# Rescheduling the last attention block, its layer norm and the final expert combine across the tensor, scalar, vector and Pool engines

A Trainium2 kernel in raw Bass, reviewed for correctness before it was run.

## The reference

~~~python
import numpy as np
import jax
import jax.numpy as jnp
def _softmax(x, axis=-1):
    return jax.nn.softmax(x, axis=axis)
def _gelu(x):
    return jax.nn.gelu(x, approximate=True)
def _silu(x):
    return jax.nn.silu(x)
def _sigmoid(x):
    return jax.nn.sigmoid(x)
def _layernorm(x, axis=-1, eps=1e-05):
    m = jnp.mean(x, axis=axis, keepdims=True)
    v = jnp.var(x, axis=axis, keepdims=True)
    return (x - m) / jnp.sqrt(v + eps)
def _scatter_add(tgt, idx, src, axis=0):
    return tgt.at[idx].add(src)
def _segment_sum(src, seg, n):
    return jax.ops.segment_sum(src, seg, n)
kernel_name = 'mk_seq_postln_d1_jaxref_r8_8e675a'
def setup_inputs(seed: int=0):
    np.random.seed(seed)
    _w = jnp.asarray
    def _L0_attn_setup():
        import jax, jax.numpy as jnp
        import numpy as np
        D_MODEL = 256
        N_HEADS = 16
        D_K = D_MODEL // N_HEADS
        EPS = 1e-06
        key = jax.random.key(seed)
        ks = jax.random.split(key, 9)
        s = 1.0 / np.sqrt(D_MODEL)
        return {'x': jax.random.normal(ks[0], (4, 512, D_MODEL), dtype=jnp.float32), 'Wq': jax.random.normal(ks[1], (D_MODEL, D_MODEL), dtype=jnp.float32) * s, 'bq': jnp.zeros((D_MODEL,), dtype=jnp.float32), 'Wk': jax.random.normal(ks[2], (D_MODEL, D_MODEL), dtype=jnp.float32) * s, 'bk': jnp.zeros((D_MODEL,), dtype=jnp.float32), 'Wv': jax.random.normal(ks[3], (D_MODEL, D_MODEL), dtype=jnp.float32) * s, 'bv': jnp.zeros((D_MODEL,), dtype=jnp.float32), 'Wo': jax.random.normal(ks[4], (D_MODEL, D_MODEL), dtype=jnp.float32) * s, 'bo': jnp.zeros((D_MODEL,), dtype=jnp.float32)}
    _L0_attn_in = _L0_attn_setup()
    def _L0_ffn_setup():
        import jax, jax.numpy as jnp
        import numpy as np
        H = 256
        E = 8
        TOPK = 2
        I_MOE = 128
        I_SH = 512
        def _silu_and_mul(gu):
            g, u = jnp.split(gu, 2, axis=-1)
            return jax.nn.silu(g) * u
        key = jax.random.key(seed)
        ks = jax.random.split(key, 6)
        s = lambda *sh: 1.0 / np.sqrt(sh[-2])
        hidden_states = jax.random.normal(ks[0], (2, 128, H), dtype=jnp.float32)
        w_gate = jax.random.normal(ks[1], (H, E), dtype=jnp.float32) * (1.0 / np.sqrt(H))
        w_gate_up = jax.random.normal(ks[2], (E, H, 2 * I_MOE), dtype=jnp.float32) * (1.0 / np.sqrt(H))
        w_down = jax.random.normal(ks[3], (E, I_MOE, H), dtype=jnp.float32) * (1.0 / np.sqrt(I_MOE))
        w_sh_gate_up = jax.random.normal(ks[4], (H, 2 * I_SH), dtype=jnp.float32) * (1.0 / np.sqrt(H))
        w_sh_down = jax.random.normal(ks[5], (I_SH, H), dtype=jnp.float32) * (1.0 / np.sqrt(I_SH))
        return {'hidden_states': hidden_states, 'w_gate': w_gate, 'w_gate_up': w_gate_up, 'w_down': w_down, 'w_sh_gate_up': w_sh_gate_up, 'w_sh_down': w_sh_down}
    _L0_ffn_in = _L0_ffn_setup()
    _d = {'L0_attn_x': _L0_attn_in['x'], 'L0_attn_Wq': _L0_attn_in['Wq'], 'L0_attn_bq': _L0_attn_in['bq'], 'L0_attn_Wk': _L0_attn_in['Wk'], 'L0_attn_bk': _L0_attn_in['bk'], 'L0_attn_Wv': _L0_attn_in['Wv'], 'L0_attn_bv': _L0_attn_in['bv'], 'L0_attn_Wo': _L0_attn_in['Wo'], 'L0_attn_bo': _L0_attn_in['bo'], 'L0_ffn_w_gate': _L0_ffn_in['w_gate'], 'L0_ffn_w_gate_up': _L0_ffn_in['w_gate_up'], 'L0_ffn_w_down': _L0_ffn_in['w_down'], 'L0_ffn_w_sh_gate_up': _L0_ffn_in['w_sh_gate_up'], 'L0_ffn_w_sh_down': _L0_ffn_in['w_sh_down']}
    _x0 = _d['L0_attn_x']
    _d['L0_attn_x'] = jax.random.normal(jax.random.fold_in(jax.random.key(seed), 1), (4, 512, 256), dtype=_x0.dtype)
    del _x0
    return _d
def reference(L0_attn_x, L0_attn_Wq, L0_attn_bq, L0_attn_Wk, L0_attn_bk, L0_attn_Wv, L0_attn_bv, L0_attn_Wo, L0_attn_bo, L0_ffn_w_gate, L0_ffn_w_gate_up, L0_ffn_w_down, L0_ffn_w_sh_gate_up, L0_ffn_w_sh_down):
    def _L0_attn_ref(x, Wq, bq, Wk, bk, Wv, bv, Wo, bo):
        import jax, jax.numpy as jnp
        import numpy as np
        D_MODEL = 256
        N_HEADS = 16
        D_K = D_MODEL // N_HEADS
        EPS = 1e-06
        b, n, _ = x.shape
        h, d = (N_HEADS, D_K)
        def proj(W, bias):
            y = jnp.einsum('bnm,dm->bnd', x, W) + bias
            return y.reshape(b, n, h, d).transpose(0, 2, 1, 3)
        Q = jax.nn.relu(proj(Wq, bq))
        K = jax.nn.relu(proj(Wk, bk))
        V = proj(Wv, bv)
        pos = jnp.arange(n, dtype=x.dtype)
        decay = jnp.exp(-pos / n)[None, None, :, None]
        Q = Q * decay
        K = K * decay
        KV = jnp.einsum('bhnd,bhne->bhde', K, V)
        Ksum = K.sum(axis=2)
        Z = 1.0 / (jnp.einsum('bhnd,bhd->bhn', Q, Ksum)[..., None] + EPS)
        out = jnp.einsum('bhnd,bhde->bhne', Q, KV) * Z
        out = out.transpose(0, 2, 1, 3).reshape(b, n, h * d)
        return jnp.einsum('bnm,dm->bnd', out, Wo) + bo
    def _L0_ffn_ref(hidden_states, w_gate, w_gate_up, w_down, w_sh_gate_up, w_sh_down):
        import jax, jax.numpy as jnp
        import numpy as np
        H = 256
        E = 8
        TOPK = 2
        I_MOE = 128
        I_SH = 512
        def _silu_and_mul(gu):
            g, u = jnp.split(gu, 2, axis=-1)
            return jax.nn.silu(g) * u
        orig_shape = hidden_states.shape
        x = hidden_states.reshape(-1, orig_shape[-1])
        router_logits = x @ w_gate
        probs = jax.nn.softmax(router_logits, axis=-1)
        topk_w, topk_ids = jax.lax.top_k(probs, TOPK)
        topk_w = topk_w / jnp.sum(topk_w, axis=-1, keepdims=True)
        combine = jnp.sum(topk_w[..., None] * jax.nn.one_hot(topk_ids, E, dtype=x.dtype), axis=1)
        gu = jnp.einsum('th,ehf->etf', x, w_gate_up)
        act = _silu_and_mul(gu)
        eo = jnp.einsum('eti,eih->eth', act, w_down)
        routed = jnp.einsum('te,eth->th', combine, eo)
        shared = _silu_and_mul(x @ w_sh_gate_up) @ w_sh_down
        return (routed + shared).reshape(orig_shape)
    x = L0_attn_x
    x = _layernorm(x + _L0_attn_ref(x, L0_attn_Wq, L0_attn_bq, L0_attn_Wk, L0_attn_bk, L0_attn_Wv, L0_attn_bv, L0_attn_Wo, L0_attn_bo), axis=-1)
    x = _layernorm(x + _L0_ffn_ref(x, L0_ffn_w_gate, L0_ffn_w_gate_up, L0_ffn_w_down, L0_ffn_w_sh_gate_up, L0_ffn_w_sh_down), axis=-1)
    return x
_drawn_inputs = setup_inputs
def setup_inputs(seed=0):
    import zlib
    import numpy as np
    out = dict(_drawn_inputs(seed))
    spreads = {'L0_attn_bq': (0.0, 0.339),
     'L0_attn_bk': (0.0, 0.394),
     'L0_attn_bv': (0.0, 0.1),
     'L0_attn_bo': (0.0, 0.1)}
    factors = {}
    for name, (base, spread) in spreads.items():
        noise = np.random.default_rng([zlib.crc32(name.encode()), seed]).standard_normal(out[name].shape)
        drawn = base * np.exp(spread * noise) if base else spread * noise
        out[name] = jnp.asarray(drawn.astype(out[name].dtype))
    for name, factor in factors.items():
        out[name] = (out[name] * factor).astype(out[name].dtype)
    return out
~~~

## The kernel before

This version passed the check below.

Parts that the change does not touch are left out, as marked.

~~~python
from contextlib import ExitStack
import numpy as np
import concourse.bass as bass
from concourse import mybir
F32 = mybir.dt.float32
F32R = mybir.dt.float32r
BF16 = mybir.dt.bfloat16
I32 = mybir.dt.int32
U32 = mybir.dt.uint32
ALU = mybir.AluOpType
ACT = mybir.ActivationFunctionType
AX = mybir.AxisListType
P = 128
NB, SEQ, D = 4, 512, 256
KD = D // P
NH, DH = 16, 16
HB = P // DH
NE, TOPK, IM, IS = 8, 2, 128, 512
CS = IS // P
TB = SEQ // P
T = NB * TB
TOK = NB * SEQ
NT = -(-((TOK * TOPK + NE * (P - 1)) // P) // 4) * 4
NSLOT = NT * P
EPS_ATT, EPS_LN = 1e-6, 1e-5
AW = KD * 2 * D + KD * D + KD * D
WKV, WQ, WO = 0, KD * 2 * D, KD * 2 * D + KD * D
SH_GU = 0
SH_DN = SH_GU + KD * 2 * IS
EX = SH_DN + CS * D
EX_W = KD * 2 * IM + D
FW = EX + NE * EX_W
CHUNK = 512
NCH = FW // CHUNK
TAG = 2
DT = D + TAG
FILLS = 5
TAG_LOADS = 4
UNIT = 2
RING = 4
WORDS = NT // RING + 1
WORD_TILES = RING + 2
NTW = (WORDS + 1) * RING
E_BITS = (NE - 1).bit_length()
C_ID, C_BLK = 0, P
C_HEAD = C_BLK + P
C_DEC = C_HEAD + HB
C_EPS = C_DEC + TB
C_IOTA = C_EPS + TB
C_TRI = C_IOTA + NE
C_TILE = C_TRI + P
C_TOK = C_TILE + NTW
C_FILL = C_TOK + T
NC_ = C_FILL + TAG
RSQRT_MAGIC = 0x5F3759DF
def build(nc, xT, x, watt, batt, bq, wffn, wgate, consts, out):
    x_scat = nc.dram_tensor("x_slots", [NSLOT, DT], F32).ap()
    y_scat = nc.dram_tensor("y_pairs", [2 * TOK, D], F32).ap()
    ctx = ExitStack()
    with ctx:
        def sb(name, shape, dt=F32):
            return ctx.enter_context(nc.sbuf_tensor(name, shape, dt))
        def sem(name):
            return ctx.enter_context(nc.semaphore(name))
# ... lines 65 to 132 left out
        PAIRS = len(pair)
# ... lines 134 to 137 left out
        bank = [ctx.enter_context(nc.psum_tensor(f"bank{i}", [P, 512], F32)) for i in range(8)]
        lg_bank = bank[7][:, 0:TB * NE]
        def x1t_bank(b, m):
            return bank[(4, 6)[m]] if b == NB - 1 else bank[2 + m]
        names = """b_cleared cst_in bias_in small_in watt_in0 watt_in1 watt_in2 res_in0 res_in1 res_in2 res_in3
            xt_in0 xt_in1 stage_in0 stage_in1 zero_in
            bf_ready bias_ready ones_ready kvw_split qw_split ow_split wf_split wf_staged_free
            xhi_ready xlo_ready kv_mm kv_out q_mm q_out kvp_mm kvm_out num_mm o_out ot_mm ot_hi_out ot_lo_out
            y_mm r_out x1_out x1t_mm x1f_out x1hi_out x1lo_out lg_mm lg_out
            hot_out rank_mm slots_out exp_in exp_out te_out scattered0 scattered1 scattered2 scattered3
            sgu_mm sg_out sh_out shh_out shl_out sdn_mm sres_out
            xt_e_mm xe_hi_out xe_lo_out egu_mm eg_out eh_out eht_mm he_hi_out he_lo_out ey_mm ey_out
            fill_made tags_out dst_out bn_out mom_out nw_out acc_out stat_out ln_out ln_last_out fin_out stored
            dve_chain pool_chain act_chain tail_norm""".split()
        S = {n: sem(n) for n in names}
        xg_in = [sem(f"xg_in{u}") for u in range(RING)]
        ey_st = [sem(f"ey_st{u}") for u in range(RING)]
        pair_in = [sem(f"pair_in{n}") for n in range(T // UNIT)]
        tag_in = [sem(f"tag_in{n}") for n in range(TAG_LOADS)]
        xt_in = [S["xt_in0"], S["xt_in1"]]
        stage_in = [S["stage_in0"], S["stage_in1"]]
        def rstd(v, link, h, fused):
            va, y, t, m = (nw[:, h, n, :] for n in range(4))
            link(v.tensor_scalar(va, mv[:, h, :, 1], EPS_LN, None, ALU.add))
            link(v.tensor_scalar(y.bitcast(I32), va.bitcast(I32), -0.5, float(RSQRT_MAGIC), ALU.mult, ALU.add))
# ... lines 163 to 178 left out
        def _(sp):
# ... lines 180 to 195 left out
            for i in range(NCH):
                if i < FILLS:
                    if i == 0:
                        sp.wait_ge(S["fill_made"], 1)
                    n = NT // FILLS
                    sp.dma_start(x_scat[i * n * P:(i + 1) * n * P, :].rearrange("(a p) d -> p a d", p=P),
# ... lines 202 to 212 left out
            for b in range(NB):
                sp.wait_ge(S[f"scattered{b}"], 16 * TOPK * TB)
            def load_tile(j, u, first=False):
                if not first:
                    sp.wait_ge(S["xt_e_mm"], j - RING + 1)
# ... lines 218 to 228 left out
            for n in range(T // UNIT):
                if n >= PAIRS:
                    sp.wait_ge(S["acc_out"], UNIT * (n - PAIRS + 1))
                rows = slice(2 * n * UNIT * P, 2 * (n + 1) * UNIT * P)
                sp.dma_start(pair[n % PAIRS].rearrange("p i j d -> p i (j d)"),
                             y_scat[rows, :].rearrange("(i p j) d -> p i (j d)", p=P, j=TOPK)).then_inc(pair_in[n], 16)
            for b in range(NB):
                sp.wait_ge(S["fin_out"], TB * (b + 1))
                sp.dma_start(out[b].rearrange("(t p) d -> p t d", p=P), x1[:, b * TB:(b + 1) * TB, 0:D]
                             ).then_inc(S["stored"], 16)
            sp.wait_ge(S["stored"], 16 * NB)
        @block.tensor
        def _(pe):
            mm = nc.tensor.matmul
            def split3(o, w_hi, w_lo, m_hi, m_lo, start, stop):
                mm(o, w_hi, m_hi, start=start, stop=False)
                mm(o, w_hi, m_lo, start=False, stop=False)
                return mm(o, w_lo, m_hi, start=False, stop=stop)
            def proj_kv(b, t):
                i = b * TB + t
                if t == 0:
# ... lines 250 to 260 left out
                if i == 0:
                    pe.wait_ge(S["ones_ready"], 2)
                    pe.wait_ge(S["bias_ready"], 1)
                mm(o, one_f[:, :], b_row[:, 0:2 * D], start=False, stop=True).then_inc(S["kv_mm"], 1)
            def proj_q(b):
                if b == 0:
                    pe.wait_ge(S["qw_split"], 2)
                for m in range(KD):
                    if b >= 1:
                        pe.wait_ge(S["q_out"], KD * (b - 1) + m + 1)
                    if b >= 3:
                        pe.wait_ge(S["x1f_out"], KD * (b - 3) + m + 1)
                    o = bank[2 + m][:, :]
                    for k in range(KD):
# ... lines 275 to 278 left out
            def k_t_v(b):
                pe.wait_ge(S["kv_out"], TB * (b + 1))
                if b >= 1:
                    pe.wait_ge(S["ot_hi_out"], KD * (b - 1) + 1)
                    pe.wait_ge(S["ot_lo_out"], KD * (b - 1) + 1)
                for m in range(KD):
                    o = bank[4][:, m * (P + 1):(m + 1) * (P + 1)]
# ... lines 286 to 288 left out
                last.then_inc(S["kvp_mm"], 1)
            def attend(b, ts):
                pe.wait_ge(S["kvm_out"], b + 1)
                pe.wait_ge(S["q_out"], KD * (b + 1))
                for t in ts:
# ... lines 294 to 301 left out
                    last.then_inc(S["num_mm"], 1)
            def o_transposed(b):
                if b >= 1:
                    pe.wait_ge(S["ot_lo_out"], KD * b)
                if b >= 2:
                    pe.wait_ge(S["lg_out"], b - 1)
# ... lines 308 to 312 left out
                last.then_inc(S["ot_mm"], 1)
            def proj_o(b):
                pe.wait_ge(S["ot_hi_out"], KD * (b + 1))
                pe.wait_ge(S["ot_lo_out"], KD * (b + 1))
                if b == 0:
                    pe.wait_ge(S["ow_split"], 2)
                for t in range(TB):
# ... lines 320 to 327 left out
                    last.then_inc(S["y_mm"], 1)
            def x1_transposed(b):
                pe.wait_ge(S["x1_out"], TB * (b + 1))
                if b < NB - 2:
                    pe.wait_ge(S["q_out"], KD * (b + 3))
# ... lines 333 to 337 left out
            def router(b):
                pe.wait_ge(S["x1f_out"], KD * (b + 1))
                pe.wait_ge(S["ot_lo_out"], KD * min(b + 2, NB))
                if b >= 1:
                    pe.wait_ge(S["lg_out"], b)
# ... lines 343 to 347 left out
            def ranks():
                pe.wait_ge(S["hot_out"], 1)
                o = bank[4][:, 0:(T + 1) * NE]
                mm(o[:, 0:T * NE], tri[:, :], hot_m[:, :], start=True, stop=False, skip_group_check=True)
                for s in range(1, T + 1):
                    last = mm(o[:, s * NE:], ones[:, :], hot_m[:, 0:(T + 1 - s) * NE], start=False, stop=(s == T),
                              skip_group_check=True)
                last.then_inc(S["rank_mm"], 1)
            def shared_gu(b, c, part=None):
                i = b * CS + c
                if c == 0:
                    pe.wait_ge(S["x1hi_out"], KD * (b + 1))
                    pe.wait_ge(S["x1lo_out"], KD * (b + 1))
                if i >= 2:
                    pe.wait_ge(S["sh_out"], i - 1)
                for g in range(2) if part is None else (part,):
                    o = bank[2 * (i % 2) + g][:, :]
# ... lines 365 to 370 left out
            def shared_dn(b):
                pe.wait_ge(S["shh_out"], CS * (b + 1))
                pe.wait_ge(S["shl_out"], CS * (b + 1))
                for t in range(TB):
                    if b >= 1:
                        pe.wait_ge(S["sres_out"], TB * (b - 1) + 2 * (t // 2) + 2)
                    o = bank[5 + t // 2][:, (t % 2) * D:(t % 2 + 1) * D]
                    for c in range(CS):
# ... lines 379 to 383 left out
            for t in range(TB):
                proj_kv(0, t)
            proj_q(0)
            pe.wait_ge(S["cst_in"], 16)
            pe.wait_ge(S["small_in"], 32)
            for b in range(NB):
                more = b + 1 < NB
                k_t_v(b)
                if more:
                    proj_kv(b + 1, 0)
                    proj_kv(b + 1, 1)
                else:
                    pe.wait_ge(S["kv_out"], T)
                    pe.wait_ge(S["wf_split"], 2 * (EX // CHUNK))
                    shared_gu(0, 0)
                attend(b, range(0, 2))
                if more:
                    proj_kv(b + 1, 2)
                    proj_kv(b + 1, 3)
                else:
                    x1_transposed(b - 1)
                attend(b, range(2, TB))
                if more:
                    proj_q(b + 1)
                o_transposed(b)
                if more and b >= 1:
                    x1_transposed(b - 1)
                if not more:
                    pe.wait_ge(S["x1f_out"], KD * (NB - 1))
                    shared_gu(0, 1)
                proj_o(b)
                if b >= 1:
                    router(b - 1)
            shared_gu(0, 2)
            x1_transposed(NB - 1)
            shared_gu(0, 3, part=0)
            router(NB - 1)
            shared_gu(0, 3, part=1)
            shared_gu(1, 0, part=0)
            pe.wait_ge(S["lg_out"], NB)
            pe.wait_ge(S["bf_ready"], 1)
            ranks()
            shared_gu(1, 0, part=1)
            shared_gu(1, 1)
            pe.wait_ge(S["r_out"], T)
            shared_dn(0)
            for b in (1, 2):
# ... lines 431 to 435 left out
                shared_dn(b)
            def e_transposed(j, u, rounds, first=False):
                pe.wait_ge(xg_in[u], 16 * rounds)
                if not first:
# ... lines 440 to 444 left out
            def weights_of(q):
                word = pe.value_load(te_i[0:1, bass.ds(q, 1)], min_val=0, max_val=(1 << (E_BITS * WORD_TILES)) - 1)
                return [((word >> (E_BITS * n)) & (NE - 1)) * EX_W + EX for n in range(WORD_TILES)]
            def e_gate_up(j, u, w, first=False):
                pe.wait_ge(S["xe_hi_out"], j + 1)
                pe.wait_ge(S["xe_lo_out"], j + 1)
# ... lines 451 to 457 left out
                last.then_inc(S["egu_mm"], 1)
            def e_h_transposed(j, u, first=False):
                pe.wait_ge(S["eh_out"], j + 1)
                if not first:
                    pe.wait_ge(S["he_lo_out"], j - 1)
                nc.tensor.transpose(bank[2 + u % 2][:, 0:P], eh[:, u % 2, :], ident).then_inc(S["eht_mm"], 1)
            def e_down(j, u, w, first=False):
                pe.wait_ge(S["he_hi_out"], j + 1)
                pe.wait_ge(S["he_lo_out"], j + 1)
# ... lines 467 to 469 left out
                split3(bank[5 + u % 2][:, 0:D], he_hi[:, u % 2, :], he_lo[:, u % 2, :], wf_hi[:, bass.ds(at, D)],
                       wf_lo[:, bass.ds(at, D)], True, True).then_inc(S["ey_mm"], 1)
            pe.wait_ge(S["te_out"], 1)
            pe.wait_ge(S["wf_split"], 2 * NCH)
            pe.wait_ge(S["sres_out"], 3 * TB)
            pe.wait_ge(S["sh_out"], 3 * CS)
            at0, at1, at2 = weights_of(0)[RING - 1:]
            e_transposed(0, 0, 1, first=True)
# ... lines 478 to 506 left out
        def _(act):
            copy, activation = nc.scalar.copy, nc.scalar.activation
            chain = [0]
            def link(ins):
                chain[0] += 1
                ins.then_inc(S["act_chain"], 1)
                act.wait_ge(S["act_chain"], chain[0])
            act.wait_ge(S["b_cleared"], 1)
            act.dma_start(b_raw[0:1, :], batt).then_inc(S["bias_in"], 16)
# ... lines 516 to 533 left out
            def q_out(b):
                for m in range(KD):
                    act.wait_ge(S["q_mm"], KD * b + m + 1)
                    if b >= 1:
                        act.wait_ge(S["num_mm"], TB * b)
                    activation(q_t[:, m, :], bank[2 + m][:, :], ACT.Relu, bias=bq_sb[:, m:m + 1]).then_inc(S["q_out"], 1)
            def ot_hi_out(b):
                act.wait_ge(S["ot_mm"], b + 1)
                if b >= 1:
                    act.wait_ge(S["y_mm"], TB * b)
                for m in range(KD):
                    copy(ot_hi[:, m, :], bank[(4, 7)[m]][:, :]).then_inc(S["ot_hi_out"], 1)
            def x1_apply(b):
                act.wait_ge(S["nw_out"], b + 1)
                for t in range(TB):
                    r = x1[:, b * TB + t, 0:D]
                    activation(r, r, ACT.Identity, scale=nw[:, 0, 1, t:t + 1], bias=nw[:, 0, 3, t:t + 1]
                               ).then_inc(S["x1_out"], 1)
            def x1f_out(b):
                act.wait_ge(S["x1t_mm"], b + 1)
                if b == 0:
                    act.wait_ge(S["zero_in"], 16 * FILLS)
                if b >= 1:
                    act.wait_ge(S["lg_mm"], b)
                    act.wait_ge(S["x1lo_out"], KD * b)
                for m in range(KD):
                    copy(x1_t[:, m, :], x1t_bank(b, m)[:, :]).then_inc(S["x1f_out"], 1)
                act.wait_ge(S["x1f_out"], KD * (b + 1))
                for m in range(KD):
                    copy(x1t_hi[:, b, m, :], x1_t[:, m, :]).then_inc(S["x1hi_out"], 1)
            def shared_sg(b, c):
                i = b * CS + c
                act.wait_ge(S["sgu_mm"], i + 1)
                if i >= 2:
                    act.wait_ge(S["sh_out"], i - 1)
                activation(sg[:, i % 2, :], bank[2 * (i % 2)][:, :], ACT.Silu).then_inc(S["sg_out"], 1)
            def shared_hh(b, c):
                i = b * CS + c
                act.wait_ge(S["sh_out"], i + 1)
                if c == 0 and b >= 1:
                    act.wait_ge(S["sdn_mm"], 2 * b)
# ... lines 575 to 582 left out
            for b in range(NB - 1):
# ... lines 584 to 588 left out
                    split_x_hi(b + 2)
                q_out(b + 1)
                ot_hi_out(b)
                if b >= 1:
                    x1f_out(b - 1)
            act.wait_ge(S["q_mm"], KD * NB)
            act.wait_ge(S["xlo_ready"], NB)
            shared_sg(0, 0)
            x1_apply(NB - 2)
            x1f_out(NB - 2)
            ot_hi_out(NB - 1)
            shared_sg(0, 1)
            shared_hh(0, 0)
            shared_hh(0, 1)
            shared_sg(0, 2)
            x1_apply(NB - 1)
            x1f_out(NB - 1)
            shared_hh(0, 2)
            shared_sg(0, 3)
            shared_hh(0, 3)
            shared_sg(1, 0)
            shared_sg(1, 1)
            act.wait_ge(S["tail_norm"], 1)
            activation(wtmp[:, 1, :], wtmp[:, 0, :], ACT.Exp).then_inc(S["exp_out"], 1)
            for b in (1, 2):
                shared_hh(b, 0)
# ... lines 615 to 618 left out
                if b < 2:
                    shared_sg(b + 1, 0)
                    shared_sg(b + 1, 1)
            def e_x_hi(j, u, first=False):
                act.wait_ge(S["xt_e_mm"], j + 1)
                if not first:
                    act.wait_ge(S["egu_mm"], j - 1)
                copy(xe_hi[:, u % 2, :, :], bank[(4, 7)[u % 2]][:, 0:KD * P].rearrange("p (k n) -> p k n", k=KD)
                     ).then_inc(S["xe_hi_out"], 1)
            def e_silu(j, u, first=False):
                act.wait_ge(S["egu_mm"], j + 1)
                if not first:
                    act.wait_ge(S["eh_out"], j - 1)
                activation(eg[:, u % 2, :], bank[u % 2][:, 0:IM], ACT.Silu).then_inc(S["eg_out"], 1)
            def e_h_hi(j, u, first=False):
                act.wait_ge(S["eht_mm"], j + 1)
                if not first:
# ... lines 636 to 675 left out
                e_y(s - 1, (s - 1) % RING, (s - 1) // RING)
            def apply_norm(b, t):
                if b < NB - 1:
                    act.wait_ge(S["ln_out"], b + 1)
                else:
                    act.wait_ge(S["ln_last_out"], 1)
                r = x1[:, b * TB + t, 0:D]
                activation(r, r, ACT.Identity, scale=nw[:, b % 2, 1, t:t + 1], bias=nw[:, b % 2, 3, t:t + 1]
                           ).then_inc(S["fin_out"], 1)
            for c in range(CS):
                shared_sg(3, c)
                shared_hh(3, c)
            for b in range(NB):
                for t in range(TB):
                    apply_norm(b, t)
        @block.vector
        def _(dve):
            v = nc.vector
            chain = [0]
            def link(*instructions):
                for ins in instructions:
                    chain[0] += 1
                    ins.then_inc(S["dve_chain"], 1)
                dve.wait_ge(S["dve_chain"], chain[0])
            def split_w(at, n):
                raw = wa_raw[:, at:at + n]
# ... lines 702 to 713 left out
            for k in range(KD):
                ins = v.tensor_tensor(xt_lo[:, 0, k, :], xt_raw[:, 0, k, :], xt_hi[:, 0, k, :].bitcast(F32), ALU.subtract)
            ins.then_inc(S["xlo_ready"], 1)
            dve.wait_ge(S["bias_in"], 32)
            link(v.tensor_copy(b_row[:, :], b_raw[:, :]))
# ... lines 719 to 737 left out
            def o_out(b, t):
# ... lines 739 to 750 left out
                last.then_inc(S["o_out"], 1)
            def ot_lo_out(b):
                if b >= 1:
                    dve.wait_ge(S["y_mm"], TB * b)
                for m in range(KD):
                    dve.wait_ge(S["ot_hi_out"], KD * b + m + 1)
                    v.tensor_tensor(ot_lo[:, m, :], bank[(4, 7)[m]][:, :], ot_hi[:, m, :].bitcast(F32),
                                    ALU.subtract).then_inc(S["ot_lo_out"], 1)
            def r_out(b, t):
                dve.wait_ge(S["y_mm"], TB * b + t + 1)
                if t == 0:
                    dve.wait_ge(S[f"res_in{b}"], 16)
                r = x1[:, b * TB + t, 0:D]
                v.tensor_tensor(r, bank[5 + t % 2][:, 0:D], r, ALU.add).then_inc(S["r_out"], 1)
                dve.wait_ge(S["r_out"], TB * b + t + 1)
                link(v.bn_stats(stat[:, t, :], r))
                return v.bn_aggr(mv[:, 0, t, :], stat[:, t, :])
            def moments(b):
                for t in range(TB):
                    last = r_out(b, t)
                last.then_inc(S["mom_out"], 1)
            def x1_norm(b):
                dve.wait_ge(S["mom_out"], b + 1)
                if b >= 1:
                    dve.wait_ge(S["x1_out"], TB * b)
                rstd(v, link, 0, fused=True).then_inc(S["nw_out"], 1)
            def top_two(b):
                dve.wait_ge(S["lg_mm"], b + 1)
                ts = slice(b * TB, (b + 1) * TB)
                v.tensor_copy(logit[:, ts, :], lg_bank.rearrange("p (t e) -> p t e", t=TB)
                              ).then_inc(S["lg_out"], 1)
                dve.wait_ge(S["lg_out"], b + 1)
                for t in range(b * TB, (b + 1) * TB):
                    link(v.max(top_v[:, t, :], logit[:, t, :]))
                    last = v.max_index(top_i[:, t, :], top_v[:, t, :], logit[:, t, :])
                link(last)
            def shared_h(b, c):
                i = b * CS + c
                dve.wait_ge(S["sg_out"], i + 1)
# ... lines 790 to 792 left out
                v.tensor_tensor(hf[:, i % 2, :], bank[2 * (i % 2) + 1][:, :], sg[:, i % 2, :], ALU.mult
                                ).then_inc(S["sh_out"], 1)
            def shared_lo(b, c):
                i = b * CS + c
# ... lines 797 to 799 left out
            def shared_out(b):
                for t in range(TB):
# ... lines 802 to 804 left out
                    if t == 0:
                        dve.wait_ge(S[f"scattered{b}"], 16 * TOPK * TB)
                    v.tensor_tensor(r, bank[5 + t // 2][:, (t % 2) * D:(t % 2 + 1) * D], r, ALU.add
                                    ).then_inc(S["sres_out"], 1)
            def route():
                link(v.tensor_copy(ix_f[:, :, :], top_i[:, :, 0:TOPK]))
                v.tensor_copy(x1[:, :, D], cst[:, C_TOK:C_TOK + T]).then_inc(S["tags_out"], 1)
                v.tensor_copy(x1[:, :, D + 1], ix_f[:, :, 0]).then_inc(S["tags_out"], 1)
                iota = cst[:, C_IOTA:C_IOTA + NE].unsqueeze(1).broadcast_to([P, T, NE])
                for j in range(TOPK):
                    link(v.tensor_tensor(hot[:, j, :].rearrange("p (t e) -> p t e", t=T), iota,
                                         ix_f[:, :, j:j + 1].broadcast_to([P, T, NE]), ALU.is_equal))
                v.tensor_tensor(hot_m[:, :], hot[:, 0, :], hot[:, 1, :], ALU.add).then_inc(S["hot_out"], 1)
                v.tensor_tensor(wtmp[:, 0, :], top_v[:, :, 1], top_v[:, :, 0], ALU.subtract).then_inc(S["tail_norm"], 1)
            def slots():
                c, ct, ci = cnt, cnt_i, None
                dve.wait_ge(S["rank_mm"], 1)
                link(v.tensor_scalar(ct[:, 0, :], bank[4][:, T * NE:(T + 1) * NE], float(P - 1), None, ALU.add))
                link(v.tensor_scalar(ct[:, 1, :], ct[:, 0, :], P.bit_length() - 1, None, ALU.logical_shift_right))
# ... lines 824 to 831 left out
                for j in range(TOPK):
                    link(v.tensor_tensor(hot[:, j, :], hot[:, j, :], pos[:, :], ALU.mult))
                    link(v.tensor_reduce(slot_f[:, j, :], hot[:, j, :].rearrange("p (t e) -> p t e", t=T), AX.X, ALU.add))
                v.tensor_copy(slot[:, :, :], slot_f[:, :, :]).then_inc(S["slots_out"], 1)
                link(v.tensor_tensor(te_c[:, :, :], c[:, 2, :].unsqueeze(1).broadcast_to([P, NTW, NE]),
                                     cst[:, C_TILE:C_TILE + NTW].unsqueeze(2).broadcast_to([P, NTW, NE]), ALU.is_le))
# ... lines 838 to 842 left out
                for n in reversed(range(WORD_TILES - 1)):
                    dst = te_w if n else te_i
                    ins = v.scalar_tensor_tensor(dst[:, :], te_w[:, :], float(1 << E_BITS), column(n), ALU.mult, ALU.add)
                    if n:
                        link(ins)
                ins.then_inc(S["te_out"], 1)
                dve.wait_ge(S["exp_out"], 1)
                link(v.tensor_scalar(wtmp[:, 2, :], wtmp[:, 1, :], 1.0, None, ALU.add))
                link(v.reciprocal(w_top[:, 0, :], wtmp[:, 2, :]))
                link(v.tensor_tensor(w_top[:, 1, :], wtmp[:, 1, :], w_top[:, 0, :], ALU.mult))
            for b in range(NB - 1):
                kvm_out(b)
                for t in range(TB):
                    o_out(b, t)
                    if b >= 1 and t == 1:
                        x1_norm(b - 1)
                if b >= 2:
                    top_two(b - 2)
                ot_lo_out(b)
                moments(b)
            b = NB - 1
            kvm_out(b)
            for t in range(TB):
                o_out(b, t)
                if t == 1:
                    x1_norm(b - 1)
            dve.wait_ge(S["xhi_ready"], NB)
            dve.wait_ge(S["q_mm"], KD * NB)
            dve.wait_ge(S["xlo_ready"], NB)
            top_two(b - 2)
            shared_h(0, 0)
            ot_lo_out(b)
            shared_h(0, 1)
            moments(b)
            x1_norm(b)
            top_two(b - 1)
            shared_lo(0, 0)
            shared_lo(0, 1)
            shared_h(0, 2)
            top_two(b)
            route()
            shared_lo(0, 2)
# ... lines 885 to 899 left out
            shared_out(2)
            def e_x_lo(j, u, first=False):
                dve.wait_ge(S["xe_hi_out"], j + 1)
                if not first:
                    dve.wait_ge(S["egu_mm"], j - 1)
                v.tensor_tensor(xe_lo[:, u % 2, :, :],
                                bank[(4, 7)[u % 2]][:, 0:KD * P].rearrange("p (k n) -> p k n", k=KD),
                                xe_hi[:, u % 2, :, :].bitcast(F32), ALU.subtract).then_inc(S["xe_lo_out"], 1)
            def e_h(j, u, first=False):
                dve.wait_ge(S["eg_out"], j + 1)
                if not first:
                    dve.wait_ge(S["eht_mm"], j - 1)
                v.tensor_tensor(eh[:, u % 2, :], bank[u % 2][:, IM:2 * IM], eg[:, u % 2, :], ALU.mult
                                ).then_inc(S["eh_out"], 1)
            def e_h_lo(j, u, first=False):
                dve.wait_ge(S["he_hi_out"], j + 1)
                if not first:
# ... lines 917 to 928 left out
            for n in range(TAG_LOADS):
                j = slice(n * NT // TAG_LOADS, (n + 1) * NT // TAG_LOADS)
                dve.wait_ge(tag_in[n], 16)
                link(v.tensor_tensor(dst_f[:, j], tag[:, j, 1], te_f[:, j.start + RING - 1:j.stop + RING - 1], ALU.not_equal))
                v.tensor_tensor(dst[:, j], dst_f[:, j], tag[:, j, 0], ALU.add).then_inc(S["dst_out"], 1)
            with dve.Fori(0, NT // RING - 1) as i:
                for w in range(RING):
                    s = i * RING + (w + 2)
                    e_x_lo(s + 2, w)
                    e_h(s + 1, (w + 3) % RING)
                    e_h_lo(s, (w + 2) % RING)
            e_h(NT - 1, (NT - 1) % RING)
            for s in (NT - 2, NT - 1):
                e_h_lo(s, s % RING)
            def combine(n):
                dve.wait_ge(pair_in[n], 16)
                tiles = range(n * UNIT, (n + 1) * UNIT)
                dve.wait_ge(S["sres_out"], tiles[-1] + 1)
                y = pair[n % PAIRS]
                link(*(v.scalar_tensor_tensor(x1[:, i, 0:D], y[:, i % UNIT, 0, :], w_top[:, 0, i:i + 1],
                                              x1[:, i, 0:D], ALU.mult, ALU.add) for i in tiles))
                for i in tiles:
                    v.scalar_tensor_tensor(x1[:, i, 0:D], y[:, i % UNIT, 1, :], w_top[:, 1, i:i + 1],
                                           x1[:, i, 0:D], ALU.mult, ALU.add).then_inc(S["acc_out"], 1)
                for i in tiles:
                    dve.wait_ge(S["acc_out"], i + 1)
                    ins = v.bn_stats(stat[:, i % TB, :], x1[:, i, 0:D])
                    if i == tiles[-1]:
                        link(ins)
                    else:
                        ins.then_inc(S["stat_out"], 1)
                dve.wait_ge(S["stat_out"], n + 1)
                b = tiles[0] // TB
                if b >= 2:
                    dve.wait_ge(S["ln_out"], b - 1)
                for i in tiles:
                    v.bn_aggr(mv[:, b % 2, i % TB, :], stat[:, i % TB, :]).then_inc(S["bn_out"], 1)
            units = iter(range(T // UNIT))
            for c in range(CS):
                shared_h(3, c)
                shared_lo(3, c)
                if c >= 1:
                    combine(next(units))
            for n in range(CS - 1, T // UNIT - UNIT):
                combine(next(units))
            shared_out(3)
            for n in units:
                combine(n)
            dve.wait_ge(S["bn_out"], T)
            dve.wait_ge(S["fin_out"], TB * (NB - 2))
            rstd(v, link, (NB - 1) % 2, fused=True).then_inc(S["ln_last_out"], 1)
        @block.gpsimd
        def _(pool):
            g = nc.gpsimd
            g.memset(fill[:, 0:D], 0.0).then_inc(S["pool_chain"], 1)
            pool.wait_ge(S["cst_in"], 16)
            g.tensor_copy(fill[:, D:DT], cst[:, C_FILL:C_FILL + TAG]).then_inc(S["pool_chain"], 1)
            pool.wait_ge(S["pool_chain"], 2)
            pool.sem_inc(S["fill_made"], 1)
            def split_x_lo(b):
                pool.wait_ge(S["xhi_ready"], b + 1)
                for k in range(KD):
                    last = g.tensor_tensor(xt_lo[:, b % 2, k, :], xt_raw[:, b % 2, k, :],
                                           xt_hi[:, b % 2, k, :].bitcast(F32), ALU.subtract)
                last.then_inc(S["xlo_ready"], 1)
            def split_chunk(i):
                pool.wait_ge(stage_in[i % 2], 16 * (i // 2 + 1))
                c = slice(i * CHUNK, (i + 1) * CHUNK)
                g.tensor_copy(wf_hi[:, c], stage[:, i % 2, :]).then_inc(S["wf_split"], 1)
                pool.wait_ge(S["wf_split"], 2 * i + 1)
                g.tensor_tensor(wf_lo[:, c], stage[:, i % 2, :], wf_hi[:, c].bitcast(F32), ALU.subtract
                                ).then_inc(S["wf_split"], 1)
            def x1_lo(b):
                pool.wait_ge(S["x1hi_out"], KD * (b + 1))
                for m in range(KD):
                    g.tensor_tensor(x1t_lo[:, b, m, :], x1_t[:, m, :], x1t_hi[:, b, m, :].bitcast(F32),
                                    ALU.subtract).then_inc(S["x1lo_out"], 1)
            per = -(-NCH // NB)
            split_x_lo(1)
            done = 0
            for b in range(NB):
                for n in range(per):
                    if done < NCH:
                        split_chunk(done)
                        done += 1
                    if n == 1 and b + 2 < NB:
                        split_x_lo(b + 2)
                    if n == 3 and b >= 1:
                        x1_lo(b - 1)
            x1_lo(NB - 1)
            pool.wait_ge(S["zero_in"], 16 * FILLS)
            pool.wait_ge(S["slots_out"], 1)
            pool.wait_ge(S["tags_out"], 2)
            pool.wait_ge(S["x1_out"], T)
            for t in range(T):
                for j in range(TOPK):
                    pool.indirect_dma_start(out=x_scat, out_offset=bass.IndirectOffsetOnAxis(ap=slot[:, j, t:t + 1], axis=0),
                                            in_=x1[:, t, :], in_offset=None).then_inc(S[f"scattered{t // TB}"], 16)
            def send(j, u):
                pool.wait_ge(S["ey_out"], j + 1)
                pool.indirect_dma_start(out=y_scat, out_offset=bass.IndirectOffsetOnAxis(ap=dst[:, j:j + 1], axis=0),
                                        in_=ey[:, u, :], in_offset=None,
                                        bounds_check=2 * TOK - 1, oob_is_err=False).then_inc(ey_st[u], 16)
            for j in range(NT):
                if j % (NT // TAG_LOADS) == 0:
                    pool.wait_ge(S["dst_out"], j // (NT // TAG_LOADS) + 1)
                send(j, j % RING)
            chain = [2]
            def link(ins):
                chain[0] += 1
                ins.then_inc(S["pool_chain"], 1)
                pool.wait_ge(S["pool_chain"], chain[0])
            for b in range(NB - 1):
                pool.wait_ge(S["bn_out"], TB * (b + 1))
                if b >= 2:
                    pool.wait_ge(S["fin_out"], TB * (b - 1))
                rstd(g, link, b % 2, fused=False).then_inc(S["ln_out"], 1)
def constants():
    p = np.arange(P)
    c = np.zeros((P, NC_), np.float32)
    c[:, C_ID:C_ID + P] = np.eye(P)
    c[:, C_BLK:C_BLK + P] = p[:, None] // DH == p[None, :] // DH
    c[:, C_HEAD:C_HEAD + HB] = p[:, None] // DH == np.arange(HB)[None, :]
    decay = np.exp(-(np.arange(TB)[None, :] * P + p[:, None]).astype(np.float32) / np.float32(SEQ))
    c[:, C_DEC:C_DEC + TB] = decay
    c[:, C_EPS:C_EPS + TB] = np.float32(EPS_ATT) / decay
    c[:, C_IOTA:C_IOTA + NE] = np.arange(NE)
# ... lines 1056 to 1062 left out
def kernel(**inputs):
# ... lines 1064 to 1082 left out
    aps = [nc.dram_tensor(f"in_{n}", v.shape, mybir.dt.from_np(v.dtype), kind="ExternalInput").ap()
           for n, v in arrays.items()]
    out = nc.dram_tensor("out_0", [NB, SEQ, D], F32, kind="ExternalOutput").ap()
# ... lines 1086 to 1089 left out
~~~

## The change

The change takes work off the vector engine and fills tensor-engine gaps around the last batch. The shared expert's first two gate/up chunks are split into halves and slotted between the attention matmuls, and the norm of batch 2 moves to Pool, with `mv` and `nw` double-buffered by batch parity. In the combine, the scalar engine weighs the second expert row and Pool adds it to the residual, so the vector engine keeps one multiply-add per tile. New semaphores (`nw_pool_out`, `nw_last_out`, `wtop_out`, `wy_out`, `add_out`) carry the new hand-offs.

~~~diff
--- before.py
+++ after.py
@@ -143,12 +143,12 @@
             xt_in0 xt_in1 stage_in0 stage_in1 zero_in
             bf_ready bias_ready ones_ready kvw_split qw_split ow_split wf_split wf_staged_free
             xhi_ready xlo_ready kv_mm kv_out q_mm q_out kvp_mm kvm_out num_mm o_out ot_mm ot_hi_out ot_lo_out
             y_mm r_out x1_out x1t_mm x1f_out x1hi_out x1lo_out lg_mm lg_out
-            hot_out rank_mm slots_out exp_in exp_out te_out scattered0 scattered1 scattered2 scattered3
+            hot_out rank_mm slots_out exp_in exp_out wtop_out te_out scattered0 scattered1 scattered2 scattered3
             sgu_mm sg_out sh_out shh_out shl_out sdn_mm sres_out
             xt_e_mm xe_hi_out xe_lo_out egu_mm eg_out eh_out eht_mm he_hi_out he_lo_out ey_mm ey_out
-            fill_made tags_out dst_out bn_out mom_out nw_out acc_out stat_out ln_out ln_last_out fin_out stored
+            fill_made tags_out dst_out bn_out mom_out nw_out nw_pool_out nw_last_out wy_out add_out acc_out stat_out ln_out ln_last_out fin_out stored
             dve_chain pool_chain act_chain tail_norm""".split()
         S = {n: sem(n) for n in names}
         xg_in = [sem(f"xg_in{u}") for u in range(RING)]
         ey_st = [sem(f"ey_st{u}") for u in range(RING)]
@@ -391,32 +391,36 @@
                 k_t_v(b)
                 if more:
                     proj_kv(b + 1, 0)
                     proj_kv(b + 1, 1)
+                    attend(b, range(0, 2))
+                    proj_kv(b + 1, 2)
+                    proj_kv(b + 1, 3)
+                    attend(b, range(2, TB))
+                    proj_q(b + 1)
+                    o_transposed(b)
+                    if b >= 1:
+                        x1_transposed(b - 1)
+                    proj_o(b)
                 else:
                     pe.wait_ge(S["kv_out"], T)
                     pe.wait_ge(S["wf_split"], 2 * (EX // CHUNK))
-                    shared_gu(0, 0)
-                attend(b, range(0, 2))
-                if more:
-                    proj_kv(b + 1, 2)
-                    proj_kv(b + 1, 3)
-                else:
+                    shared_gu(0, 0, part=0)
+                    attend(b, range(0, 2))
+                    shared_gu(0, 0, part=1)
+                    pe.wait_ge(S["x1f_out"], KD * (NB - 2))
+                    shared_gu(0, 1, part=0)
+                    attend(b, range(2, TB))
+                    shared_gu(0, 1, part=1)
+                    o_transposed(b)
+                    proj_o(b)
+                    pe.wait_ge(S["sh_out"], 2)
                     x1_transposed(b - 1)
-                attend(b, range(2, TB))
-                if more:
-                    proj_q(b + 1)
-                o_transposed(b)
-                if more and b >= 1:
-                    x1_transposed(b - 1)
-                if not more:
-                    pe.wait_ge(S["x1f_out"], KD * (NB - 1))
-                    shared_gu(0, 1)
-                proj_o(b)
                 if b >= 1:
                     router(b - 1)
             shared_gu(0, 2)
             x1_transposed(NB - 1)
+            pe.wait_ge(S["x1f_out"], KD * (NB - 1))
             shared_gu(0, 3, part=0)
             router(NB - 1)
             shared_gu(0, 3, part=1)
             shared_gu(1, 0, part=0)
@@ -543,12 +547,17 @@
                     act.wait_ge(S["y_mm"], TB * b)
                 for m in range(KD):
                     copy(ot_hi[:, m, :], bank[(4, 7)[m]][:, :]).then_inc(S["ot_hi_out"], 1)
             def x1_apply(b):
-                act.wait_ge(S["nw_out"], b + 1)
+                if b == NB - 1:
+                    act.wait_ge(S["nw_last_out"], 1)
+                elif b == NB - 2:
+                    act.wait_ge(S["nw_pool_out"], 1)
+                else:
+                    act.wait_ge(S["nw_out"], b + 1)
                 for t in range(TB):
                     r = x1[:, b * TB + t, 0:D]
-                    activation(r, r, ACT.Identity, scale=nw[:, 0, 1, t:t + 1], bias=nw[:, 0, 3, t:t + 1]
+                    activation(r, r, ACT.Identity, scale=nw[:, b % 2, 1, t:t + 1], bias=nw[:, b % 2, 3, t:t + 1]
                                ).then_inc(S["x1_out"], 1)
             def x1f_out(b):
                 act.wait_ge(S["x1t_mm"], b + 1)
                 if b == 0:
@@ -594,13 +603,13 @@
             act.wait_ge(S["q_mm"], KD * NB)
             act.wait_ge(S["xlo_ready"], NB)
             shared_sg(0, 0)
             x1_apply(NB - 2)
-            x1f_out(NB - 2)
+            shared_sg(0, 1)
             ot_hi_out(NB - 1)
-            shared_sg(0, 1)
             shared_hh(0, 0)
             shared_hh(0, 1)
+            x1f_out(NB - 2)
             shared_sg(0, 2)
             x1_apply(NB - 1)
             x1f_out(NB - 1)
             shared_hh(0, 2)
@@ -681,14 +690,26 @@
                     act.wait_ge(S["ln_last_out"], 1)
                 r = x1[:, b * TB + t, 0:D]
                 activation(r, r, ACT.Identity, scale=nw[:, b % 2, 1, t:t + 1], bias=nw[:, b % 2, 3, t:t + 1]
                            ).then_inc(S["fin_out"], 1)
+            def weigh_second(n):
+                act.wait_ge(pair_in[n], 16)
+                act.wait_ge(S["wtop_out"], 1)
+                for i in range(n * UNIT, (n + 1) * UNIT):
+                    y = pair[n % PAIRS][:, i % UNIT, 1, :]
+                    activation(y, y, ACT.Identity, scale=w_top[:, 1, i:i + 1]).then_inc(S["wy_out"], 1)
             for c in range(CS):
                 shared_sg(3, c)
                 shared_hh(3, c)
+                if c in (1, 2):
+                    weigh_second(c - 1)
+            for n in range(2, T // UNIT - UNIT):
+                weigh_second(n)
             for b in range(NB):
                 for t in range(TB):
                     apply_norm(b, t)
+                if b < UNIT:
+                    weigh_second(T // UNIT - UNIT + b)
         @block.vector
         def _(dve):
             v = nc.vector
             chain = [0]
@@ -763,18 +784,20 @@
                 r = x1[:, b * TB + t, 0:D]
                 v.tensor_tensor(r, bank[5 + t % 2][:, 0:D], r, ALU.add).then_inc(S["r_out"], 1)
                 dve.wait_ge(S["r_out"], TB * b + t + 1)
                 link(v.bn_stats(stat[:, t, :], r))
-                return v.bn_aggr(mv[:, 0, t, :], stat[:, t, :])
+                return v.bn_aggr(mv[:, b % 2, t, :], stat[:, t, :])
             def moments(b):
+                if b >= 2:
+                    dve.wait_ge(S["nw_out"], b - 1)
                 for t in range(TB):
                     last = r_out(b, t)
                 last.then_inc(S["mom_out"], 1)
             def x1_norm(b):
                 dve.wait_ge(S["mom_out"], b + 1)
-                if b >= 1:
-                    dve.wait_ge(S["x1_out"], TB * b)
-                rstd(v, link, 0, fused=True).then_inc(S["nw_out"], 1)
+                if b >= 2:
+                    dve.wait_ge(S["x1_out"], TB * (b - 1))
+                rstd(v, link, b % 2, fused=True).then_inc(S["nw_last_out" if b == NB - 1 else "nw_out"], 1)
             def top_two(b):
                 dve.wait_ge(S["lg_mm"], b + 1)
                 ts = slice(b * TB, (b + 1) * TB)
                 v.tensor_copy(logit[:, ts, :], lg_bank.rearrange("p (t e) -> p t e", t=TB)
@@ -848,9 +871,10 @@
                 ins.then_inc(S["te_out"], 1)
                 dve.wait_ge(S["exp_out"], 1)
                 link(v.tensor_scalar(wtmp[:, 2, :], wtmp[:, 1, :], 1.0, None, ALU.add))
                 link(v.reciprocal(w_top[:, 0, :], wtmp[:, 2, :]))
-                link(v.tensor_tensor(w_top[:, 1, :], wtmp[:, 1, :], w_top[:, 0, :], ALU.mult))
+                v.tensor_tensor(w_top[:, 1, :], wtmp[:, 1, :], w_top[:, 0, :], ALU.mult).then_inc(S["wtop_out"], 1)
+                dve.wait_ge(S["wtop_out"], 1)
             for b in range(NB - 1):
                 kvm_out(b)
                 for t in range(TB):
                     o_out(b, t)
@@ -863,17 +887,15 @@
             b = NB - 1
             kvm_out(b)
             for t in range(TB):
                 o_out(b, t)
-                if t == 1:
-                    x1_norm(b - 1)
             dve.wait_ge(S["xhi_ready"], NB)
             dve.wait_ge(S["q_mm"], KD * NB)
             dve.wait_ge(S["xlo_ready"], NB)
+            shared_h(0, 0)
+            shared_h(0, 1)
+            ot_lo_out(b)
             top_two(b - 2)
-            shared_h(0, 0)
-            ot_lo_out(b)
-            shared_h(0, 1)
             moments(b)
             x1_norm(b)
             top_two(b - 1)
             shared_lo(0, 0)
@@ -943,13 +965,12 @@
             def combine(n):
                 dve.wait_ge(pair_in[n], 16)
                 tiles = range(n * UNIT, (n + 1) * UNIT)
                 dve.wait_ge(S["sres_out"], tiles[-1] + 1)
+                dve.wait_ge(S["add_out"], tiles[-1] + 1)
                 y = pair[n % PAIRS]
-                link(*(v.scalar_tensor_tensor(x1[:, i, 0:D], y[:, i % UNIT, 0, :], w_top[:, 0, i:i + 1],
-                                              x1[:, i, 0:D], ALU.mult, ALU.add) for i in tiles))
                 for i in tiles:
-                    v.scalar_tensor_tensor(x1[:, i, 0:D], y[:, i % UNIT, 1, :], w_top[:, 1, i:i + 1],
+                    v.scalar_tensor_tensor(x1[:, i, 0:D], y[:, i % UNIT, 0, :], w_top[:, 0, i:i + 1],
                                            x1[:, i, 0:D], ALU.mult, ALU.add).then_inc(S["acc_out"], 1)
                 for i in tiles:
                     dve.wait_ge(S["acc_out"], i + 1)
                     ins = v.bn_stats(stat[:, i % TB, :], x1[:, i, 0:D])
@@ -966,12 +987,13 @@
             units = iter(range(T // UNIT))
             for c in range(CS):
                 shared_h(3, c)
                 shared_lo(3, c)
-                if c >= 1:
+                if c in (1, 2):
                     combine(next(units))
-            for n in range(CS - 1, T // UNIT - UNIT):
+            for n in range(2, T // UNIT - UNIT):
                 combine(next(units))
+            dve.wait_ge(S["add_out"], T)
             shared_out(3)
             for n in units:
                 combine(n)
             dve.wait_ge(S["bn_out"], T)
@@ -984,8 +1006,13 @@
             pool.wait_ge(S["cst_in"], 16)
             g.tensor_copy(fill[:, D:DT], cst[:, C_FILL:C_FILL + TAG]).then_inc(S["pool_chain"], 1)
             pool.wait_ge(S["pool_chain"], 2)
             pool.sem_inc(S["fill_made"], 1)
+            chain = [2]
+            def link(ins):
+                chain[0] += 1
+                ins.then_inc(S["pool_chain"], 1)
+                pool.wait_ge(S["pool_chain"], chain[0])
             def split_x_lo(b):
                 pool.wait_ge(S["xhi_ready"], b + 1)
                 for k in range(KD):
                     last = g.tensor_tensor(xt_lo[:, b % 2, k, :], xt_raw[:, b % 2, k, :],
@@ -1012,10 +1039,15 @@
                         split_chunk(done)
                         done += 1
                     if n == 1 and b + 2 < NB:
                         split_x_lo(b + 2)
-                    if n == 3 and b >= 1:
+                    if n == 3 and b >= 1 and b < NB - 1:
                         x1_lo(b - 1)
+                    if n == 0 and b == NB - 1:
+                        pool.wait_ge(S["mom_out"], b)
+                        pool.wait_ge(S["x1_out"], TB * (b - 1))
+                        rstd(g, link, (b - 1) % 2, fused=False).then_inc(S["nw_pool_out"], 1)
+            x1_lo(NB - 2)
             x1_lo(NB - 1)
             pool.wait_ge(S["zero_in"], 16 * FILLS)
             pool.wait_ge(S["slots_out"], 1)
             pool.wait_ge(S["tags_out"], 2)
@@ -1032,18 +1064,27 @@
             for j in range(NT):
                 if j % (NT // TAG_LOADS) == 0:
                     pool.wait_ge(S["dst_out"], j // (NT // TAG_LOADS) + 1)
                 send(j, j % RING)
-            chain = [2]
-            def link(ins):
-                chain[0] += 1
-                ins.then_inc(S["pool_chain"], 1)
-                pool.wait_ge(S["pool_chain"], chain[0])
-            for b in range(NB - 1):
+            def add_second(n):
+                pool.wait_ge(S["wy_out"], UNIT * (n + 1))
+                b = n * UNIT // TB
+                if b < NB - 1:
+                    pool.wait_ge(S["sres_out"], TB * (b + 1))
+                else:
+                    pool.wait_ge(S[f"scattered{b}"], 16 * TOPK * TB)
+                for i in range(n * UNIT, (n + 1) * UNIT):
+                    g.tensor_tensor(x1[:, i, 0:D], pair[n % PAIRS][:, i % UNIT, 1, :], x1[:, i, 0:D], ALU.add
+                                    ).then_inc(S["add_out"], 1)
+            def norm(b):
                 pool.wait_ge(S["bn_out"], TB * (b + 1))
                 if b >= 2:
                     pool.wait_ge(S["fin_out"], TB * (b - 1))
                 rstd(g, link, b % 2, fused=False).then_inc(S["ln_out"], 1)
+            for n in range(T // UNIT):
+                add_second(n)
+                if n % UNIT and n >= 3:
+                    norm((n - 3) // 2)
 def constants():
     p = np.arange(P)
     c = np.zeros((P, NC_), np.float32)
     c[:, C_ID:C_ID + P] = np.eye(P)
~~~

## The check

The check is the build for the chip, then a run in the instruction-level simulator with its race detector on. The run must end, and the outputs must be finite and agree with the reference within bounds. The ways it can end:

A. it passes
B. a data race: two accesses to the same memory (SBUF, PSUM or DRAM) that nothing orders, a PSUM bank conflict among them
C. a semaphore race: a wait that different increments can meet, or an increment or clear that is not ordered with a wait and can change what the wait sees
D. deadlock or hang: instructions wait on each other for ever, whether the build finds the cycle, the simulator stops, or the run times out
E. NaN or inf turns up in an output or on the way
F. wrong values: finite, but they differ from the reference by more than the check allows
G. a read of memory that was never written or still holds another tile's data, or an access out of bounds
H. the build refuses the kernel: no space, an operand or instruction that the hardware rules do not allow, or a check of the builder such as low-precision accumulation
I. the chip stops the program with an error

## The review, before the run

The order of the last batch (b = 3) is the riskiest part, because four in-order engine streams were permuted against each other.

**Bank 7, `lg_out` and `ot_lo_out`.** Bank 7 holds both `lg_bank` (router logits) and the second half of the transposed attention output. The unchanged `o_transposed(b)` guards this with `if b >= 2: pe.wait_ge(S["lg_out"], b - 1)`. For b = 3 it needs `lg_out` >= 2.

The only visible increment of `lg_out` is in `top_two`, one per call. Before the tail, the vector loop has called only `top_two(0)`, at b = 2, so the count is 1. The second increment must come from `top_two(1)`, which is `top_two(b - 2)` in the tail.

The old tail ran `top_two(b - 2)` before `ot_lo_out(b)`. The new tail runs `shared_h(0, 0)`, `shared_h(0, 1)`, `ot_lo_out(b)`, `top_two(b - 2)`. Tracing each engine:
- Vector: `shared_h(0, 1)` can finish, because `shared_gu(0, 1, part=1)` comes before `o_transposed(3)` on the tensor engine. Then `ot_lo_out(3)` waits for `ot_hi_out` >= 7.
- Scalar: `x1_apply(2)` and `shared_sg(0, 1)` finish. Then `ot_hi_out(3)` waits for `ot_mm` >= 4.
- Tensor: the fourth `ot_mm` increment comes from `o_transposed(3)`, which waits for `lg_out` >= 2.
- The second `lg_out` increment stands behind `ot_lo_out(3)` in the vector stream.

This is a closed cycle: vector waits on scalar, scalar on tensor, tensor on vector. The loop form for b = 2 keeps the right order: `top_two(0)` first, then `ot_lo_out(2)`. Nothing else visible raises `lg_out`.

**Banks 2 and 3.** `shared_gu(0, 1)` now precedes `x1_transposed(2)`. `q_out` >= 8 (in `attend`) and the new wait `x1f_out` >= 4 free the banks first. `sh_out` >= 2 protects them before the transpose, and `x1f_out` >= 6 protects them before `shared_gu(0, 3)`. Safe.

**Pool norm of batch 2.** Pool reaches it after chunk 15 and waits for `mom_out` >= 3 and `x1_out` >= 8. Both come from work before the stall. It uses half 0 of `mv` and `nw`, while `x1_norm(3)` uses half 1. `moments(3)` waits for `nw_out` >= 2 before rewriting half 1 of `mv`. `mom_out` sits only on the last `bn_aggr`, the same last-instruction pattern the passing kernel uses for `xlo_ready`. Safe.

**`nw` in the final norm.** Pool waits for `x1_out` >= 16 before scattering, so both halves are free. Later reuse is held by `fin_out`. Safe.

**`pool_chain`.** `chain = [2]` moved up without change, after the two initial increments. Counts continue from 3. Safe.

**Combine.** `wy_out` and `add_out` each reach 16. `add_second(n)` waits for `UNIT * (n + 1)`, and `combine(n)` waits for the matching `add_out`. `acc_out` follows both reads of the pair buffer, so the SP reload stays ordered. For batch 3, Pool adds after `scattered3` and `shared_out(3)` waits for `add_out` >= 16. `weigh_second(7)` follows `apply_norm(1)`, which needs `ln_out` >= 2 and so `bn_out` >= 8, and combines 0 to 3 supply that. Its load needs `acc_out` of at most 12 with two or more pair buffers. No cycle there.

**`w_top`.** Row 1 now signals `wtop_out` and the scalar engine waits on it. Safe.

**Numerics.** The order of addition changes. The effect is tiny in fp32.

**Build.** There are about 115 named semaphores against the 256 on the core, of which some are reserved. The new operands are plain fp32 SBUF views.

The place that deserves the least trust is `ot_lo_out(b)` ahead of `top_two(b - 2)`, against the `lg_out` wait in `o_transposed`.

Chances: A 3%, B 2%, C 1%, D 92%, E 0.3%, F 0.7%, G 0.3%, H 0.5%, I 0.2%.

Forecast: D.

## The result

The version deadlocked.

~~~text
DeadlockException: Deadlock detected!
simulate(): machine quiescent with 20 timeline(s) still parked — deadlock:
  core 0 I-110: parked on SemWait { wait: SyncWait { sync_type: semaphore, id: 153, ant_name: Some("scattered0"), wait_mode: sem_ge_imm, wait_value: Some(128), wait_reg: None }, receive_overhead_ns: 0 }
  core 0 I-3644: parked on SemWait { wait: SyncWait { sync_type: semaphore, id: 134, ant_name: Some("ot_mm"), wait_mode: sem_ge_imm, wait_value: Some(4), wait_reg: None }, receive_overhead_ns: 4 }
  core 0 I-4319: parked on SemWait { wait: SyncWait { sync_type: semaphore, id: 135, ant_name: Some("ot_hi_out"), wait_mode: sem_ge_imm, wait_value: Some(7), wait_reg: None }, receive_overhead_ns: 7 }
  core 0 I-4321: parked on DeviceAcquire { device: Engine { engine: DVE, component: WAIT_STAGE }, role: OTHER, parts: DeviceParts { mask: 65535, mode: 0 } }
  core 0 I-4323: parked on DeviceAcquire { device: Engine { engine: DVE, component: WAIT_STAGE }, role: OTHER, parts: DeviceParts { mask: 65535, mode: 0 } }
  core 0 I-4325: parked on DeviceAcquire { device: Engine { engine: DVE, component: WAIT_STAGE }, role: OTHER, parts: DeviceParts { mask: 65535, mode: 0 } }
  core 0 I-4327: parked on DeviceAcquire { device: Engine { engine: DVE, component: WAIT_STAGE }, role: OTHER, parts: DeviceParts { mask: 65535, mode: 0 } }
  core 0 I-4328: parked on DeviceAcquire { device: Engine { engine: DVE, component: WAIT_STAGE }, role: OTHER, parts: DeviceParts { mask: 65535, mode: 0 } }
  core 0 I-4330: parked on DeviceAcquire { device: Engine { engine: DVE, component: WAIT_STAGE }, role: OTHER, parts: DeviceParts { mask: 65535, mode: 0 } }
  core 0 I-4331: parked on DeviceAcquire { device: Engine { engine: DVE, component: WAIT_STAGE }, role: OTHER, parts: DeviceParts { mask: 65535, mode: 0 } }
  core 0 I-4333: parked on DeviceAcquire { device: Engine { engine: DVE, component: WAIT_STAGE }, role: OTHER, parts: DeviceParts { mask: 65535, mode: 0 } }
  core 0 I-4966: parked on SemWait { wait: SyncWait { sync_type: semaphore, id: 142, ant_name: Some("x1hi_out"), wait_mode: sem_ge_imm, wait_value: Some(6), wait_reg: None }, receive_overhead_ns: 35 }
  core 0 I-4967: parked on DeviceAcquire { device: Engine { engine: Pool, component: WAIT_STAGE }, role: OTHER, parts: DeviceParts { mask: 65535, mode: 0 } }
  core 0 I-4969: parked on DeviceAcquire { device: Engine { engine: Pool, component: WAIT_STAGE }, role: OTHER, parts: DeviceParts { mask: 65535, mode: 0 } }
  core 0 I-4970: parked on DeviceAcquire {
~~~

## The repair

A later version passed the same check. Against the failing version:

~~~diff
--- before.py
+++ after.py
@@ -885,22 +885,22 @@
                 ot_lo_out(b)
                 moments(b)
             b = NB - 1
             kvm_out(b)
             for t in range(TB):
                 o_out(b, t)
             dve.wait_ge(S["xhi_ready"], NB)
             dve.wait_ge(S["q_mm"], KD * NB)
             dve.wait_ge(S["xlo_ready"], NB)
+            top_two(b - 2)
             shared_h(0, 0)
             shared_h(0, 1)
             ot_lo_out(b)
-            top_two(b - 2)
             moments(b)
             x1_norm(b)
             top_two(b - 1)
             shared_lo(0, 0)
             shared_lo(0, 1)
             shared_h(0, 2)
             top_two(b)
             route()
             shared_lo(0, 2)
~~~

## Which parts matter

Each of these was run through the same check:

- only the part of the repair at lines 894 to 894 (from `shared_h(0, 0)`) of the failing version: failed with a data race ("RaceCondition: Single-core race (core 0) / READ(logit) without proper synchronization with prior op WRITE(logit) which is DVE instruction #192, but this READ is only synchronized with DVE instructions through #187. / Prior Instruction I-4339 : DVE TensorCopy wait:S[lg_mm]>=2 out=[dt.float32@logit_set+32:[[128, 128], [1, 32]]] in=[dt.float32@bank7_set:[[512, 128], [1, 32]]]  update:S[lg_out]++1")
- only the part of the repair at lines 897 to 897 (from `top_two(b - 2)`) of the failing version: deadlocked, as before

## Why

The fault is the place of `top_two(b - 2)` in the vector engine's tail. There b = 3, so the call is `top_two(1)`, and the change put it after `ot_lo_out(b)`.

Only `top_two` is seen to raise `lg_out`, by one per call. Before the tail, the vector loop has called it once, as `top_two(0)` in trip b = 2, so the count is 1.

The three streams, in code order:
- Vector: `shared_h(0, 0)`, `shared_h(0, 1)`, `ot_lo_out(3)`, then `top_two(1)`, which would make `lg_out` 2. After a wait on `y_mm` >= TB * 3 = 12, which `proj_o(2)` meets, `ot_lo_out(3)` waits for `ot_hi_out` >= KD * 3 + 0 + 1 = 7.
- Scalar: `x1_apply(2)`, `shared_sg(0, 1)`, then `ot_hi_out(3)`. That starts with `act.wait_ge(S["ot_mm"], b + 1)`, which is 4, and only then makes the copies that raise `ot_hi_out` past 6.
- Tensor: `shared_gu(0, 1, part=1)`, then `o_transposed(3)`. Its `pe.wait_ge(S["lg_out"], b - 1)` asks for 2, and it comes before `last.then_inc(S["ot_mm"], 1)`, the fourth increment.

So vector waits on scalar, scalar on tensor, and tensor on a vector instruction that stands behind the waiting one.

The message shows two of the three waits: I-3644 on `ot_mm` at 4 and I-4319 on `ot_hi_out` at 7. The other parked lines follow from the cycle:
- The DVE `WAIT_STAGE` lines are instructions held up on the vector engine.
- I-4966 on `x1hi_out` at 6 is Pool in `x1_lo(2)`, since KD * 3 = 6. That needs `x1f_out(2)`, which now stands after `ot_hi_out(3)` on the scalar engine.
- I-110 on `scattered0` at 128 = 16 * TOPK * TB is SP, waiting for scatters that Pool issues after `x1_lo`.

The repair moves `top_two(b - 2)` ahead of `shared_h(0, 0)`. Its own wait, `lg_mm` >= 2, depends on `router(1)`, which the tensor engine issues at the end of trip b = 2, before any of the stalled work. `lg_out` can then reach 2 with no help from the stalled instructions. This cures the cycle; no wait was weakened to quiet the check.

The part runs show that both halves are needed:
- Removing the late call alone deadlocked as before. Nothing then raises `lg_out` to 2 ahead of `ot_lo_out(3)`.
- Adding the early call alone leaves `top_two(1)` in twice and fails with a race on `logit`. The write named there, at `logit_set+32` with `wait:S[lg_mm]>=2`, is the copy of `top_two(1)`. The early copy raises `lg_out` to 2, so the late copy's `dve.wait_ge(S["lg_out"], b + 1)` is already met before its own increment. Its `v.max` is then not ordered after its `tensor_copy`. This race belongs to the half repair, not to the failing version.

The repair as printed touches nothing else. The Pool norm, the split `shared_gu` halves, the parity buffers and the new combine hand-offs therefore all stand in the version that passed.

Two points stay open. The message is cut off within the fifteenth of 20 timelines, and the tensor engine's own line is not among those printed. Its wait on `lg_out` is read from the code and agrees with the repair. That the racing copy is the late one is inferred from the counts.

## On a chip

A chip would be expected to hang as well, because the cycle is made of the kernel's own semaphore waits and needs no checker. This rests on the code and two pages of the Trainium skill: "Debugging Trainium Hangs" lists unsatisfiable semaphore waits as a cause of hangs, and "TensorE: Matmul & The Clock Gate" says the Vector and Scalar queues are strict FIFO and that the tensor engine pulls only weight loads ahead. Not run on a chip.

## The review in hindsight

The review named the cause and chose the right letter.

The deciding step was to count `lg_out` for b = 3 instead of trusting the unchanged guard: "The only visible increment of `lg_out` is in `top_two`, one per call", with one call made before the tail and two required. It then laid out the tensor, scalar and vector streams in order and closed the cycle. Two of the waits it predicted, `ot_mm` >= 4 and `ot_hi_out` >= 7, are the values the tool printed.

The comparison with trip b = 2, where `top_two(0)` precedes `ot_lo_out(2)`, was a good cross-check: the working order was already in the kernel.

Its finding that the Pool norm does not block also fits the message, which parks Pool further on, in `x1_lo(2)`. No real flaw shows in the deciding part.

## What to carry to other kernels

When calls are reordered inside one engine's stream, take each semaphore that the moved call raises, find every wait on it, in the other engines and in its own, and count what has been raised by then. A guard left untouched by the edit, such as the `lg_out` wait on a shared PSUM bank, can depend on the old order. When such a call is moved, remove the old copy too: a second copy raises the count again, and a wait for a fixed value can then be met too early, as the race in the part run shows.
